# A change to a kernel

A Trainium2 kernel in Tile for eight cores. Each change is traced through the code before it is run; then its result is given, and at the end why.

## The inputs

From the reference program:

~~~python
kernel_name = 'mk_xattn_ffn_d2_seqx_r8_3f48c3'
~~~

The reference program's inputs, by name, type and shape, before any split over the cores:

~~~text
x: bfloat16 [16, 64, 512]
ctx_4096: bfloat16 [16, 64, 512]
L0_ffn_U1: bfloat16 [512, 128]
L0_ffn_V1: bfloat16 [128, 2752]
L0_ffn_U2: bfloat16 [1376, 128]
L0_ffn_V2: bfloat16 [128, 512]
L0_ffn_b1: bfloat16 [2752]
L0_ffn_b2: bfloat16 [512]
L1_xattn_Wq: bfloat16 [1536, 512]
L1_xattn_Wk: bfloat16 [384, 512]
L1_xattn_Wv: bfloat16 [384, 512]
L1_xattn_Wo: bfloat16 [512, 1536]
L1_ffn_gate_w: bfloat16 [16, 512]
L1_ffn_bias: bfloat16 [16]
L1_ffn_Wg: bfloat16 [16, 256, 512]
L1_ffn_Wu: bfloat16 [16, 256, 512]
L1_ffn_Wd: bfloat16 [16, 512, 256]
L1_ffn_Sg: bfloat16 [256, 512]
L1_ffn_Su: bfloat16 [256, 512]
L1_ffn_Sd: bfloat16 [512, 256]
~~~

## The kernel

This version passes the check below.

~~~python
from contextlib import ExitStack, nullcontext
from concourse import bass, mybir, masks
from concourse.libnrt import PhysicalAddress, logical_to_physical_core_id
from concourse.replica_groups import get_dma_mask_from_physical
F32 = mybir.dt.float32
F16 = mybir.dt.float16
BF = mybir.dt.bfloat16
ACTF = mybir.ActivationFunctionType
ALU = mybir.AluOpType
AX = mybir.AxisListType
P = 128
D = 512
INTER = 1376
NF = 11
HEADS = 16
HD = 96
NE = 16
HALF = D // 2
I32 = mybir.dt.int32
SURE = 9
DEEP = 12
EXTRA = 9
GROUPS = [list(range(8))]
def input_shard_spec():
    s = ("core_a", "core_b", "hbm")
    return {"x": (s, None, None), "ctx_4096": (s, None, None)}
def kernel(tc, ins, outs):
    nc = tc.nc
    ET = mybir.EngineType
    out = outs[0]
    V, S, G, T, SP = nc.vector, nc.scalar, nc.gpsimd, nc.tensor, nc.sync
    with tc.sbuf_pool(name="const", bufs=1) as cp, tc.sbuf_pool(name="wts", bufs=1) as wp, \
            tc.sbuf_pool(name="act", bufs=1) as ap, tc.sbuf_pool(name="moew", bufs=1) as mw, \
            tc.sbuf_pool(name="moea", bufs=2) as ma, tc.psum_pool(name="ps", bufs=1) as pp:
        def st(shape, dt, name):
            return ap.tile(shape, dt, name=name)
        def bank(name, shape=None, dt=F32):
            return pp.tile(shape or [P, 512], dt, name=name, tag=name)
        xb = st([P, D], BF, "xb")
        cb = st([P, D], BF, "cb")
        SP.dma_start(out=xb[:], in_=ins["x"][:, :, :].rearrange("b c n -> (b c) n"))
        S.dma_start(out=cb[:], in_=ins["ctx_4096"][:, :, :].rearrange("b c n -> (b c) n"))
        bias = cp.tile([P, NE], BF, name="bias")
        SP.dma_start(out=bias[:], in_=ins["L1_ffn_bias"][:].unsqueeze(0).to_broadcast([P, NE]))
        U1 = wp.tile([P, 4, P], BF, name="U1")
        SP.dma_start(out=U1[:], in_=ins["L0_ffn_U1"].rearrange("(k p) r -> p k r", p=P))
        WkT = wp.tile([P, 4, 384], BF, name="WkT")
        SP.dma_start_transpose(WkT[:], ins["L1_xattn_Wk"][:, :])
        b1r = cp.tile([2 * NF, P], BF, name="b1r")
        G.memset(b1r[:], 0.0)
        V1 = wp.tile([P, 2 * INTER + 32], BF, name="V1")
        G.memset(V1[:, 2 * INTER:2 * INTER + 32], 0.0)
        SP.dma_start(out=V1[:, 0:2 * INTER], in_=ins["L0_ffn_V1"][:, :])
        U2 = wp.tile([P, NF, P], BF, name="U2")
        SP.dma_start(out=U2[:, 0:10, :], in_=ins["L0_ffn_U2"][0:1280, :].rearrange("(k p) r -> p k r", p=P))
        SP.dma_start(out=U2[0:96, 10, :], in_=ins["L0_ffn_U2"][1280:INTER, :])
        b2 = cp.tile([1, D], BF, name="b2")
        SP.dma_start(out=b2[:], in_=ins["L0_ffn_b2"][:].unsqueeze(0))
        V2 = wp.tile([P, D], BF, name="V2")
        SP.dma_start(out=V2[:], in_=ins["L0_ffn_V2"][:, :])
        SP.dma_start(out=b1r[0:NF, :], in_=ins["L0_ffn_b1"][0:NF * P].rearrange("(j p) -> j p", p=P))
        SP.dma_start(out=b1r[NF:2 * NF - 1, :], in_=ins["L0_ffn_b1"][INTER:INTER + 10 * P].rearrange("(j p) -> j p", p=P))
        SP.dma_start(out=b1r[2 * NF - 1:2 * NF, 0:96], in_=ins["L0_ffn_b1"][INTER + 10 * P:2 * INTER].unsqueeze(0))
        WvT = wp.tile([P, 4, 384], BF, name="WvT")
        SP.dma_start_transpose(WvT[:], ins["L1_xattn_Wv"][:, :])
        WqT = wp.tile([P, 4, 1536], BF, name="WqT")
        SP.dma_start_transpose(WqT[:], ins["L1_xattn_Wq"][:, :])
        WoC = wp.tile([P, 12, D], BF, name="WoC")
        SP.dma_start_transpose(WoC[:], ins["L1_xattn_Wo"][:, :])
        WoT = wp.tile([P, HEADS, D], BF, name="WoT")
        def spread_wo():
            src = WoC[:].rearrange("p (g c) n -> p g c n", c=3)
            dst = WoT[:].rearrange("p (g h) n -> p g h n", h=4)
            for h in range(4):
                a, b = h * HD, (h + 1) * HD
                while a < b:
                    n = min(b, a - a % P + P) - a
                    SP.dma_start(out=dst[a - h * HD:a - h * HD + n, :, h, :], in_=src[a % P:a % P + n, :, a // P, :])
                    a += n
        iot = cp.tile([P, NE], F32, name="iot")
        G.iota(iot[:], pattern=[[1, NE]], base=0, channel_multiplier=0, allow_small_or_imprecise_dtypes=True)
        gwT = wp.tile([P, 4, NE], BF, name="gwT")
        SP.dma_start_transpose(gwT[:], ins["L1_ffn_gate_w"][:, :])
        def expert_w(s, g, u, d):
            if wts.get(s) is None:
                wts[s] = (mw.tile([P, 4, 512], BF, name="wgu%d" % (s + 1)), mw.tile([P, 2, D], BF, name="wd%d" % (s + 1)))
            wgu, wd = wts[s]
            SP.dma_start_transpose(wgu[:, :, 0:256], g)
            SP.dma_start_transpose(wgu[:, :, 256:512], u)
            SP.dma_start_transpose(wd[:], d)
            return wgu, wd
        idf = cp.tile([P, P], F32, name="idf")
        masks.make_identity(nc, idf[:])
        zw = cp.tile([P, D], BF, name="zw")
        V.memset(zw[:], 0.0)
        idb = cp.tile([P, P], BF, name="idb")
        G.tensor_copy(idb[:], idf[:])
        idh = cp.tile([P, P], F16, name="idh")
        G.tensor_copy(idh[:], idf[:])
        ones = cp.tile([1, P], BF, name="ones")
        G.memset(ones[:], 1.0)
        nhalf = cp.tile([P, 1], F32, name="nhalf")
        G.memset(nhalf[:], -0.5)
        bd = cp.tile([P, 16, 8], F32, name="bd")
        G.memset(bd[:], 1.0)
        warm0 = cp.tile([1, 1], F32, name="warm0")
        S.activation(warm0[:], zw[0:1, 0:1], ACTF.Exp)
        def keep_warm(bk, n):
            w = bank(bk)
            for i in range(n):
                T.matmul(w[:], zw[:, 0:P], zw[:], start=True, stop=True)
        def normalizer(bn, name, between):
            mv = st([P, 2], F32, name + "mv")
            ve = st([P, 1], F32, name + "ve")
            rs = st([P, 1], F32, name + "rs")
            V.bn_aggr(mv[:], bn)
            V.tensor_scalar(ve[:], mv[:, 1:2], 1e-5, None, ALU.add)
            G.tensor_tensor(rs[:], ve[:], nhalf[:], ALU.pow)
            between()
            return mv, rs
        def layernorm(x, name, between):
            bn = st([P, 2, 6], F32, name + "bn")
            nb = st([P, 1], F32, name + "nb")
            y = ap.tile([P, D], F32, name=name + "y", tag="lny")
            for i in range(2):
                V.bn_stats(bn[:, i, :], x[i][:])
            xs = ap.tile([P, HALF], F32, name=name + "xs", tag="lnxs")
            S.activation(xs[:], x[0][:], ACTF.Copy)
            mv, rs = normalizer(bn[:].rearrange("p a b -> p (a b)"), name, between)
            V.scalar_tensor_tensor(nb[:], mv[:, 0:1], -1.0, rs[:], ALU.mult, ALU.mult)
            V.tensor_scalar(y[:, 0:HALF], xs[:], mv[:, 0:1], rs[:, 0:1], ALU.subtract, ALU.mult)
            S.activation(y[:, HALF:D], x[1][:], ACTF.Identity, bias=nb[:, 0:1], scale=rs[:, 0:1])
            return y
        def transpose_f32(y, bks):
            for k in range(4):
                T.transpose(bks[k // 2][:, k % 2, :], y[:, k * P:(k + 1) * P], idf[:])
        def split(src, hi, lo):
            S.activation(hi, src, ACTF.Copy)
            V.tensor_tensor(lo, src, hi, ALU.subtract)
        def split2(bks, hi, lo):
            for j in range(2):
                split(bks[j][:], hi[:, 2 * j:2 * j + 2, :], lo[:, 2 * j:2 * j + 2, :])
        region = ExitStack()
        region.enter_context(tc.manual_schedule(engines={ET.PE, ET.DVE, ET.Activation, ET.Pool}))
        with nullcontext():
            mx = st([P, 1], F32, "mx")
            ek = st([P, D], F32, "ek")
            ks = st([P, 1], F32, "ks")
            kr = st([P, 1], F32, "kr")
            def key_max():
                V.tensor_reduce(mx[:], cb[:], AX.X, ALU.max, negate=True)
                S.activation(ek[:], cb[:], ACTF.Exp, bias=mx[:, 0:1], accum_out=ks[:])
            keep_warm("b7", 6)
            bf = st([P, NE], F32, "bf")
            G.tensor_copy(bf[:], bias[:])
            bn0 = st([P, 6], F32, "bn0")
            V.bn_stats(bn0[:], xb[:])
            mv0, rs0 = normalizer(bn0[:], "l0", key_max)
            y0 = ap.tile([P, D], F32, name="l0y", tag="lny")
            for c in (0, HALF):
                V.tensor_scalar(y0[:, c:c + HALF], xb[:, c:c + HALF], mv0[:, 0:1], rs0[:, 0:1], ALU.subtract, ALU.mult)
            rows = bf[:].unsqueeze(2).to_broadcast([P, NE, NE])
            cols = bf[:].unsqueeze(1).to_broadcast([P, NE, NE])
            rk = st([P, NE, NE], F32, "rk")
            oh = st([P, NE, NE], F32, "oh")
            G.affine_select(out=bd[:], in_=bd[:], compare_op=ALU.is_ge, fill=0.0, base=0, pattern=[[-8, 16], [0, 8]], channel_multiplier=1)
            G.affine_select(out=bd[:], in_=bd[:], compare_op=ALU.is_ge, fill=0.0, base=7, pattern=[[8, 16], [0, 8]], channel_multiplier=-1)
            U1f = wp.tile([P, 4, P], F32, name="U1f")
            G.tensor_copy(U1f[:], U1[:])
            V2f = wp.tile([P, D], F32, name="V2f")
            zz = cp.tile([P, NE], F32, name="zz")
            G.memset(zz[:], 0.0)
            pc = bank("b0", [P, 4, P], BF)
            for k in range(4):
                T.transpose(pc[:, k, :], cb[:, k * P:(k + 1) * P], idb[:])
            ctT = st([P, 4, P], BF, "ctT")
            S.activation(ctT[:], pc[:], ACTF.Copy)
            ctTf = ap.tile([P, 4, P], F32, name="ctTf", tag="wide0")
            S.activation(ctTf[:], pc[:], ACTF.Copy)
            pq = [bank(bk, [P, 2, P]) for bk in ("b4", "b5")]
            keep_warm("b7", 1)
            transpose_f32(y0, pq)
            gmx, qd, gs, gr, qn = [], [], [], [], []
            for j in range(2):
                gmx.append(st([P, 32], F32, "gmx%d" % j))
                qd.append(st([P, 32, 8], F32, "qd%d" % j))
                gs.append(st([P, 32], F32, "gs%d" % j))
                gr.append(st([P, 32], F32, "gr%d" % j))
                qn.append(st([P, 2, P], F32, "qn%d" % j))
                pqj = pq[j][:].rearrange("p k (g e) -> p (k g) e", e=8)
                V.tensor_reduce(gmx[j][:], pqj, AX.X, ALU.max)
                V.tensor_tensor(qd[j][:], pqj, gmx[j][:].unsqueeze(2).to_broadcast([P, 32, 8]), ALU.subtract)
                S.activation(qd[j][:], qd[j][:], ACTF.Exp)
            pe = [bank(bk, [P, 2, P]) for bk in ("b1", "b6")]
            transpose_f32(ek, pe)
            ekT = ap.tile([P, 4, P], F32, name="ekT", tag="wide1")
            for j in range(2):
                S.activation(ekT[:, 2 * j:2 * j + 2, :], pe[j][:], ACTF.Copy)
            x = [bank("b2", [P, HALF]), bank("b3", [P, HALF])]
            def add_to_x(lhsT, rhs, halves=(0, 1), start=False, stop=False):
                for i in halves:
                    T.matmul(x[i][:], lhsT, rhs[:, i * HALF:(i + 1) * HALF], start=start, stop=stop, skip_group_check=True)
            add_to_x(idb[:], xb[:], start=True)
            keep_warm("b7", 3)
            pqs = [bank(bk, [P, 2, P]) for bk in ("b0", "b4")]
            qs = st([P, D], F32, "qs")
            kvs = st([P, P], F32, "kvs")
            for j in range(2):
                V.tensor_reduce(gs[j][:], qd[j][:], AX.X, ALU.add)
            for j in range(2):
                V.reciprocal(gr[j][:], gs[j][:])
            for j in range(2):
                (G, V)[j].tensor_tensor(qn[j][:].rearrange("p k (g e) -> p (k g) e", e=8), qd[j][:], gr[j][:].unsqueeze(2).to_broadcast([P, 32, 8]), ALU.mult)
            U2f = wp.tile([P, NF, P], F32, name="U2f")
            G.tensor_copy(U2f[:, 0:10, :], U2[:, 0:10, :])
            G.tensor_copy(U2f[0:96, 10, :], U2[0:96, 10, :])
            V.reciprocal(kr[:], ks[:])
            pkv = bank("b7", [P, P])
            for k in range(4):
                T.matmul(pkv[:], ekT[:, k, :], ctTf[:, k, :], start=(k == 0), stop=(k == 3))
            V.scalar_tensor_tensor(kvs[:], pkv[:], kr[:, 0:1], bd[:].rearrange("p a b -> p (a b)"), ALU.mult, ALU.mult)
            for j in range(2):
                for k in range(2):
                    T.transpose(pqs[j][:, k, :], qn[j][:, k, :], idf[:])
                S.activation(qs[:, HALF * j:HALF * j + HALF], pqs[j][:].rearrange("p k c -> p (k c)"), ACTF.Copy)
            warm_silu = st([1, 1], F32, "warm_silu")
            S.activation(warm_silu[:], zw[0:1, 0:1], ACTF.Silu)
            keep_warm("b5", 1)
            add_to_x(kvs[:], qs[:], stop=True)
            pb = bank("b6", [P, 2 * NF], BF)
            T.transpose(pb[:], b1r[:], idb[0:2 * NF, 0:2 * NF])
            b1c = cp.tile([P, 2 * NF], F32, name="b1c")
            S.activation(b1c[:], pb[:], ACTF.Copy)
            V.tensor_tensor(rk[:], cols, rows, ALU.is_equal)
            G.affine_select(out=rk[:], in_=rk[:], compare_op=ALU.is_ge, fill=0.0, base=-1, pattern=[[1, NE], [-1, NE]], channel_multiplier=0)
            V.tensor_tensor(oh[:], cols, rows, ALU.is_gt)
        seli = st([1, NE + 1], I32, "seli")
        def expert_order():
            V.tensor_tensor(rk[:], rk[:], oh[:], ALU.add)
            rank = st([P, NE], F32, "rank")
            V.tensor_reduce(rank[:], rk[:], AX.X, ALU.add)
            V.tensor_tensor(oh[:], rank[:].unsqueeze(1).to_broadcast([P, NE, NE]), iot[:].unsqueeze(2).to_broadcast([P, NE, NE]), ALU.is_equal)
            sel = st([1, NE + 1], F32, "sel")
            b8 = st([1, 8], F32, "b8")
            V.max(b8[:], bf[0:1, :])
            V.tensor_tensor(rk[0:1], oh[0:1], iot[0:1].unsqueeze(1).to_broadcast([1, NE, NE]), ALU.mult)
            V.tensor_reduce(sel[:, 0:NE], rk[0:1], AX.X, ALU.add)
            can = st([1, NE], F32, "can")
            V.tensor_scalar(can[:], bf[0:1, :], 1.0, None, ALU.add)
            V.tensor_scalar(can[:], can[:], b8[:, 3:4], None, ALU.is_ge)
            V.tensor_reduce(sel[:, NE:NE + 1], can[:], AX.X, ALU.add)
            V.tensor_copy(seli[:], sel[:])
        wts = {EXTRA - 2 + i: (WoC[:, 6 * i:6 * i + 4, :], WoC[:, 6 * i + 4:6 * i + 6, :]) for i in range(2)}
        def load_shared():
            wts[-1] = expert_w(-1, ins["L1_ffn_Sg"][:, :], ins["L1_ffn_Su"][:, :], ins["L1_ffn_Sd"][:, :])
        def load_slot(s):
            e = nc.values_load(seli[0:1, s:s + 1], engines=[mybir.EngineType.SP], min_val=0, max_val=NE - 1)
            one = lambda w: ins[w][bass.ds(e, 1)].rearrange("o a b -> (o a) b")
            wts[s] = expert_w(s, one("L1_ffn_Wg"), one("L1_ffn_Wu"), one("L1_ffn_Wd"))
        tiles = [(0, 4), (4, 8), (8, 11)]
        scale = 1.0 / (96.0 ** 0.5)
        kT = st([HD, 4, 2, P], F32, "kT")
        vs = st([P, 2, 384], F16, "vs")
        with nullcontext():
            y1 = layernorm(x, "l1", lambda: None)
            G.tensor_copy(V2f[:], V2[:])
            expert_order()
            load_shared()
            spread_wo()
            for s in range(EXTRA):
                load_slot(s)
            keep_warm("b0", 6)
            ph = [bank("b4", [P, 2, P]), bank("b5", [P, 2, P])]
            hT = st([P, 4, P], F32, "hT1")
            transpose_f32(y1, ph)
            for j in range(2):
                S.activation(hT[:, 2 * j:2 * j + 2, :], ph[j][:], ACTF.Copy)
            add_to_x(ones[:], b2[:])
            pP = bank("b6", [P, P])[:]
            for k in range(4):
                T.matmul(pP, U1f[:, k, :], hT[:, k, :], start=(k == 0), stop=(k == 3))
            keep_warm("b0", 2)
            pgs = [bank("b%d" % (4 + n), [P, 4, P]) for n in range(3)]
            pus = [bank("b%d" % ((7 + n) % 8), [P, 4, P]) for n in range(3)]
            Ph = st([P, P], BF, "Ph")
            Pl = st([P, P], BF, "Pl")
            split(pP, Ph[:], Pl[:])
            aas = []
            for n, (j0, j1) in enumerate(tiles):
                for pp_, last in ((Ph, False), (Pl, True)):
                    for i, pt in ((0, pgs[n]), (1, pus[n])):
                        for j in range(j0, j1):
                            c = i * INTER + j * P
                            T.matmul(pt[:, j - j0, :], V1[:, c:c + P], pp_[:], start=(j == j0 and not last), stop=last, skip_group_check=True)
                m = j1 - j0
                sg = ma.tile([P, 4, P], F32, name="sg", tag="sg")
                aa = ap.tile([P, 4, P], F32, name="aa%d" % n, tag="wide%d" % n)
                for j in range(m):
                    S.activation(sg[:, j, :], pgs[n][:, j, :], ACTF.Silu, bias=b1c[:, j0 + j:j0 + j + 1])
                    V.scalar_tensor_tensor(aa[:, j, :], pus[n][:, j, :], b1c[:, NF + j0 + j:NF + j0 + j + 1], sg[:, j, :], ALU.add, ALU.mult)
                aas.append(aa)
            warm_exp = st([1, 1], F32, "warm_exp")
            S.activation(warm_exp[:], zw[0:1, 0:1], ACTF.Exp)
            pZ = bank("b4", [P, P])
            for n, (j0, j1) in enumerate(tiles):
                for j in range(j0, j1):
                    w = P if j < 10 else 96
                    T.matmul(pZ[:], U2f[0:w, j, :], aas[n][0:w, j - j0, :], start=(j == 0), stop=(j == NF - 1))
            Zf = st([P, P], F32, "Zf")
            V.tensor_copy(Zf[:], pZ[:])
            pkc = bank("b1", [HD, 4, P])
            for g in range(4):
                for k in range(4):
                    T.matmul(pkc[:, g, :], WkT[:, k, g * HD:(g + 1) * HD], ctT[:, k, :], start=(k == 0), stop=(k == 3))
                if g == 1:
                    add_to_x(Zf[:], V2f[:], stop=True)
            S.activation(kT[:, :, :, 0:64], pkc[:].rearrange("p g (b s) -> p g b s", b=2), ACTF.Copy)
            pvc = bank("b5", [P, 384])
            for k in range(4):
                T.matmul(pvc[:], ctT[:, k, :], WvT[:, k, :], start=(k == 0), stop=(k == 3))
            y2 = layernorm(x, "l2", lambda: None)
            keep_warm("b0", 2)
            ph2 = [bank("b6", [P, 2, P]), bank("b7", [P, 2, P])]
            transpose_f32(y2, ph2)
            h2h = st([P, 4, P], BF, "hTh")
            h2l = st([P, 4, P], BF, "hTl")
            split2(ph2, h2h, h2l)
        qT = st([HD, 4, 2, 4, 64], F32, "qT")
        def proj_k(g):
            pk = bank("b0", [HD, P])
            for src, k0 in ((h2h, 0), (h2l, 4)):
                for k in range(4):
                    T.matmul(pk[:], WkT[:, k, g * HD:(g + 1) * HD], src[:, k, :], start=(k0 + k == 0), stop=(k0 + k == 7))
            S.activation(kT[:, g, :, 64:128], pk[:].rearrange("p (b s) -> p b s", b=2), ACTF.Copy)
        def proj_q(g, kfirst=False):
            pq_ = bank("b%d" % (4 + g % 2), [HD, 4, P])
            for src, k0 in ((h2h, 0), (h2l, 4)):
                for i in range(4):
                    h = g * 4 + i
                    for k in range(4):
                        T.matmul(pq_[:, i, :], WqT[:, k, h * HD:(h + 1) * HD], src[:, k, :], start=(k0 + k + i == 0), stop=(k0 + k == 7), skip_group_check=True)
                if kfirst and k0 == 0:
                    proj_k(g)
            S.activation(qT[:, g].rearrange("p b i q -> p i b q"), pq_[:].rearrange("p i (b q) -> p i b q", b=2), ACTF.Copy, scale=scale)
        def vproj():
            pv = bank("b1", [P, 384])
            for k in range(4):
                T.matmul(pv[:], h2h[:, k, :], WvT[:, k, :], start=(k == 0), stop=False)
            for k in range(4):
                T.matmul(pv[:], h2l[:, k, :], WvT[:, k, :], start=False, stop=(k == 3))
            for b in range(2):
                S.activation(vs[64:128, b, :], pv[b * 64:(b + 1) * 64, :], ACTF.Copy)
        ats = {}
        pscs = {}
        def scores(g):
            if g < 3:
                psc = bank("b%d" % (6 + g % 2), [P, 4, P])
                pscs[g] = [psc[:, i, :] for i in range(4)], [psc[:, i:i + 2, :] for i in (0, 2)]
            else:
                pb = [bank(bk, [P, 2, P]) for bk in ("b7", "b6")]
                pscs[g] = [pb[i // 2][:, i % 2, :] for i in range(4)], [t[:] for t in pb]
            for b in range(2):
                for i in range(2):
                    T.matmul(pscs[g][0][b * 2 + i], qT[:, g, b, 2 * i:2 * i + 2, :], kT[:, g, b, :], start=True, stop=True)
        def softmax(g, mid=None):
            sm = ma.tile([P, 4], F32, name="sm", tag="sm")
            for b in range(2):
                V.tensor_reduce(sm[:, 2 * b:2 * b + 2], pscs[g][1][b], AX.X, ALU.max, negate=True)
            at = ap.tile([P, 4, P], F16, name="at%d" % g)
            ss = ma.tile([P, 4], F32, name="ss", tag="ss")
            for i in range(4):
                S.activation(at[:, i, :], pscs[g][0][i], ACTF.Exp, bias=sm[:, i:i + 1], accum_out=ss[:, i:i + 1])
            if mid:
                mid()
            for i in range(4):
                V.reciprocal(ss[:, i:i + 1], ss[:, i:i + 1])
                V.tensor_scalar(at[:, i, :], at[:, i, :], ss[:, i:i + 1], None, ALU.mult)
            ats[g] = at
        aTs, oTs = {}, {}
        def attn_t(g):
            aTs[g] = ma.tile([P, 4, P], F16, name="aT", tag="aT")
            if g < 3:
                pT = bank("b1", [P, 4, P], F16)
                for i in range(4):
                    T.transpose(pT[:, i, :], ats[g][:, i, :], idh[:])
                V.tensor_copy(aTs[g][:], pT[:])
            else:
                for b in range(2):
                    pT = bank(("b1", "b0")[b], [P, 2, P], F16)
                    for i in range(2):
                        T.transpose(pT[:, i, :], ats[g][:, 2 * b + i, :], idh[:])
                    dst = aTs[g][:, 2 * b:2 * b + 2, :]
                    if b:
                        V.tensor_copy(dst, pT[:])
                    else:
                        S.activation(dst, pT[:], ACTF.Copy)
        def attn_v(g):
            oTs[g] = ap.tile([HD, 4, P], F16, name="oT%d" % g)
            if g < 3:
                pav = bank("b%d" % (4 + (g + 1) % 2), [HD, 4, 2, 64])
                for b in range(2):
                    T.matmul(pav[:, :, b, :], vs[:, b, g * HD:(g + 1) * HD], aTs[g][:, 2 * b:2 * b + 2, :], start=True, stop=True)
                src = pav[:].rearrange("p h b q -> p h (b q)")
                S.activation(oTs[g][:], src, ACTF.Copy)
            else:
                for b in range(2):
                    pav = bank(("b4", "b5")[b], [HD, 4, 64])
                    T.matmul(pav[:], vs[:, b, g * HD:(g + 1) * HD], aTs[g][:, 2 * b:2 * b + 2, :], start=True, stop=True)
                    dst = oTs[g][:, :, 64 * b:64 * b + 64]
                    if b:
                        V.tensor_copy(dst, pav[:])
                    else:
                        S.activation(dst, pav[:], ACTF.Copy)
        def attn_o(g, halves=(0, 1), stop=False):
            for i in halves:
                for h in range(4):
                    add_to_x(oTs[g][:, h, :], WoT[0:HD, 4 * g + h, :], (i,), stop=(stop and h == 3))
        mine = [st([P, HALF], BF, "mine%d" % i) for i in range(2)]
        class Slot:
            pass
        def gate_up(s, ks=range(4), o=None, last=False):
            if o is None:
                o = Slot()
                o.wgu, o.wd = wts[s]
                o.pgu = [bank(bk, [P, 2, 1 if last else 2, P]) for bk in (("b0", "b6", "b7")[s % 3], "b3")[:1 + last]]
            for i, pt in enumerate(o.pgu):
                cs = (i, i + 2) if last else range(4)
                for k in ks:
                    for n, c in enumerate(cs):
                        T.matmul(pt[:].rearrange("p a b t -> p (a b) t")[:, n, :], o.wgu[:, k, c * P:(c + 1) * P], h3h[:, k, :], start=(k == 0 and n == 0), stop=(k == 3), skip_group_check=True)
            return o
        def glu(s, o):
            o.z = []
            for i, pt in enumerate(o.pgu):
                m = 2 // len(o.pgu)
                sl = ma.tile([P, m, P], F32, name="sl", tag="sl%d" % m)
                S.activation(sl[:], pt[:, 0], ACTF.Silu)
                z = ap.tile([P, m, P], BF, name="z", tag="z%d" % (s % 3) if m == 2 else "last%d_%d" % (s, i))
                V.tensor_tensor(z[:], pt[:, 1], sl[:], ALU.mult)
                o.z += [z[:, j, :] for j in range(m)]
        acc = [st([P, HALF], F32, "acc%d" % i) for i in range(2)]
        cws = st([P, NE], F32, "cws")
        halves = [slice(c * HALF, (c + 1) * HALF) for c in range(2)]
        def shared_down(o):
            for c in range(2):
                for i in range(2):
                    T.matmul(x[c][:], o.z[i], o.wd[:, i, halves[c]], start=False, stop=(i == 1), skip_group_check=True)
                S.activation(acc[c][:], x[c][:], ACTF.Copy)
        def down(s, o, last=False, banks=None):
            o.pd = [bank(bk, [P, HALF]) for bk in banks or (("b1", "b4"), ("b5", "b2"))[s % 2]]
            order = [(c, i) for i in range(2) for c in range(2)] if last else [(c, i) for c in range(2) for i in range(2)]
            for c, i in order:
                T.matmul(o.pd[c][:], o.z[i], o.wd[:, i, halves[c]], start=(i == 0), stop=(i == 1))
        def accumulate(s, o, dst, c):
            V.scalar_tensor_tensor(dst[c][:], o.pd[c][:], cws[:, s:s + 1], acc[c][:], ALU.mult, ALU.add)
        def experts(slots, begun=None, more=None):
            live = {}
            slots = list(slots)
            n = len(slots)
            def finish(d):
                o = live[d]
                down(slots[d], o, banks=[("b0", "b6", "b7")[(slots[d] + i) % 3] for i in (2, 0)] if d == n - 2 else None)
                accumulate(slots[d], o, acc, 0)
                if d == n - 2:
                    return
                scaled = ma.tile([P, HALF], F32, name="scaled", tag="scaled")
                S.activation(scaled[:], o.pd[1][:], ACTF.Copy, scale=cws[:, slots[d]:slots[d] + 1])
                G.tensor_tensor(acc[1][:], acc[1][:], scaled[:], ALU.add)
            if more:
                down(*more)
                for c in range(2):
                    accumulate(*more, acc, c)
            for t, s in enumerate(slots):
                if s >= EXTRA:
                    wts[s] = wts[s - EXTRA]
                    load_slot(s)
                if t == n - 1:
                    for d in range(max(t - 3, 0) if n < 4 else t - 2, t):
                        finish(d)
                live[t] = begun if begun and t == 0 else gate_up(s, last=(t == n - 1))
                glu(s, live[t])
                if 2 <= t < n - 1:
                    finish(t - 2)
            accumulate(slots[n - 2], live[n - 2], acc, 1)
            down(slots[n - 1], live[n - 1], True)
            for c in range(2):
                accumulate(slots[n - 1], live[n - 1], mine, c)
            return slots[n - 1], live[n - 1]
        counts = []
        def load_count():
            counts.append(nc.values_load(seli[0:1, NE:NE + 1], engines=[ET.PE, ET.Activation, ET.DVE, ET.SP, ET.Pool], min_val=0, max_val=NE))
        with nullcontext():
            proj_q(0, True)
            for b in range(2):
                S.activation(vs[0:64, b, :], pvc[b * 64:(b + 1) * 64, :], ACTF.Copy)
            vproj()
            scores(0)
            softmax(0)
            proj_k(1)
            proj_q(1)
            proj_k(2)
            attn_t(0)
            scores(1)
            attn_v(0)
            softmax(1)
            proj_q(2)
            proj_k(3)
            attn_t(1)
            scores(2)
            attn_v(1)
            softmax(2)
            proj_q(3)
            attn_o(0, (0,))
            attn_t(2)
            scores(3)
            softmax(3, lambda: attn_v(2))
            attn_o(0, (1,))
            attn_o(1)
            attn_t(3)
            attn_o(2, (0,))
            attn_v(3)
            attn_o(2, (1,))
            attn_o(3, stop=True)
            warm_silu2 = st([1, 1], F32, "warm_silu2")
            S.activation(warm_silu2[:], zw[0:1, 0:1], ACTF.Silu)
            keep_warm("b6", 6)
            y3 = layernorm(x, "l3", load_count)
            ph3 = [bank("b4", [P, 2, P]), bank("b5", [P, 2, P])]
            transpose_f32(y3, ph3)
            h3h = st([P, 4, P], BF, "hTh")
            h3l = st([P, 4, P], BF, "hTl")
            split2(ph3, h3h, h3l)
            plg = bank("b1", [P, NE])
            def logits(src, k0, ks):
                for k in ks:
                    T.matmul(plg[:], src[:, k, :], gwT[:, k, :], start=(k0 + k == 0), stop=(k0 + k == 7))
            logits(h3h, 0, (0, 1))
            shared = gate_up(-1, (0, 1))
            logits(h3h, 0, (2, 3))
            logits(h3l, 4, range(4))
            gate_up(-1, (2, 3), shared)
            t16 = st([P, NE], F32, "t16")
            S.activation(t16[:], plg[:], ACTF.Tanh, scale=0.5)
            sc16 = st([P, NE], F32, "sc16")
            V.tensor_scalar(sc16[:], t16[:], 0.5, 0.5, ALU.mult, ALU.add)
            V.tensor_tensor(sc16[:], sc16[:], bias[:], ALU.add)
            m8 = st([P, 8], F32, "m8")
            V.max(m8[:], sc16[:])
            gt = st([P, NE], F32, "gt")
            ngt = st([P, 1], F32, "ngt")
            V.tensor_scalar(gt[:], sc16[:], m8[:, 3:4], None, ALU.is_gt, ALU.add, accum_out=ngt[:])
            eq = st([P, NE], F32, "eq")
            V.tensor_scalar(eq[:], sc16[:], m8[:, 3:4], None, ALU.is_equal)
            glu(-1, shared)
            cs = st([P, NE], F32, "cs")
            V.tensor_tensor_scan(cs[:], eq[:], zz[:], ngt[:, 0:1], ALU.add, ALU.add)
            ws = st([P, 1], F32, "ws")
            V.tensor_reduce(ws[:], m8[:, 0:4], AX.X, ALU.add)
            V.tensor_scalar(ws[:], ws[:], 1e-20, None, ALU.add)
            slot0 = gate_up(0)
            shared_down(shared)
            wr = st([P, 1], F32, "wr")
            V.reciprocal(wr[:], ws[:])
            V.scalar_tensor_tensor(cs[:], cs[:], 4.0, eq[:], ALU.is_le, ALU.mult)
            V.tensor_tensor(cs[:], cs[:], gt[:], ALU.add)
            cw = st([P, NE], F32, "cw")
            V.scalar_tensor_tensor(cw[:], cs[:], wr[:, 0:1], sc16[:], ALU.mult, ALU.mult)
            G.tensor_tensor(rk[:], oh[:], cw[:].unsqueeze(1).to_broadcast([P, NE, NE]), ALU.mult)
            V.tensor_reduce(cws[:], rk[:], AX.X, ALU.add)
            done = experts(range(SURE), slot0)
        region.close()
        count = counts[0]
        with tc.If(count > SURE, preferred_fallthrough_block=False):
            deep = experts(range(SURE, DEEP), more=done)
            with tc.If(count > DEEP, preferred_fallthrough_block=False):
                experts(range(DEEP, NE), more=deep)
        every = [st([P, 7, HALF], BF, "every%d" % i) for i in range(2)]
        full = out[:, :, :].rearrange("(r b) c n -> (b c) r n", r=8)
        with tc.collective(replica_groups=GROUPS, shared_outs=[e[:] for e in every], sems=2) as cc:
            for arm in tc.SwitchCoreId([ET.Pool, ET.SP]):
                rank = arm.logical % 8
                home = [PhysicalAddress.from_phys(logical_to_physical_core_id(arm.logical - rank + r, arm.node_id_4), node_id=arm.node_id_4) for r in range(8)]
                mask = [get_dma_mask_from_physical(home[r].phys, home[0].phys) for r in range(8)]
                if rank:
                    for i, recv in enumerate(cc.sems):
                        cc.remote_dma(every[i][:, rank - 1, :], mine[i][:], remote_sem=recv, pid=home[0].pnc, routing_id=home[0].rid, dma_engine_mask=mask[rank])
                else:
                    cc.wait_entry_barrier(synchronizes=[e[:] for e in every])
                    cols = [slice(i * HALF, (i + 1) * HALF) for i in range(2)]
                    for i in range(2):
                        SP.dma_start(out=full[:, 0, cols[i]], in_=mine[i][:])
                    for i, recv in enumerate(cc.sems):
                        cc.wait_inc(recv, sum(m.bit_count() for m in mask[1:]), acquire=[every[i][:]])
                        SP.dma_start(out=full[:, 1:8, cols[i]], in_=every[i][:])
~~~

## The check

Each version is built for the chip and then run in the instruction-level simulator with its race detector on. The run must end, and the outputs must be finite and agree with the reference within bounds. A version can fail by a data race, a semaphore race, a deadlock, NaN or inf, wrong values, a read of memory that it has not written, or a refusal by the build. The simulator fills memory that was never written with NaN and refuses most reads of bytes that still belong to an earlier tile. Tile gives a tile its slot at its first write; tiles of one tag take their slots in the order in which the code first writes them, while other ready work may be reordered; a deadlock over slots is found when the kernel is built. The race detector takes semaphore waits and drains, with what follows from them, as order. Queue order serves between TensorE's matmuls and transposes, except in the row-tile case below; on another engine it does not order a compute instruction's write after an earlier compute instruction's read, whatever the distance. It also counts as data races, when nothing orders them, two engines on one PSUM bank and 32-partition quadrant, reads included; two matmuls from different row tiles of one tiling mode into one bank and quadrant; and two Pool instructions in which different Q7 cores both read or both write the same 16 partitions, the cores being counted from each operand's start partition. A wait on an engine's compute instruction covers its earlier compute instructions. Most reads of SBUF or PSUM bytes last written under another tensor's name are refused, padding included.

## Change 1, to the kernel above

~~~diff
--- before.py
+++ after.py
@@ -20,6 +20,7 @@
 SURE = 9
 DEEP = 12
 EXTRA = 9
+FUSED = 3
 GROUPS = [list(range(8))]
 def input_shard_spec():
     s = ("core_a", "core_b", "hbm")
@@ -440,6 +441,7 @@
                 o.z += [z[:, j, :] for j in range(m)]
         acc = [st([P, HALF], F32, "acc%d" % i) for i in range(2)]
         cws = st([P, NE], F32, "cws")
+        cwb = st([P, FUSED, P], F32, "cwb")
         halves = [slice(c * HALF, (c + 1) * HALF) for c in range(2)]
         def shared_down(o):
             for c in range(2):
@@ -467,9 +469,7 @@
                 S.activation(scaled[:], o.pd[1][:], ACTF.Copy, scale=cws[:, slots[d]:slots[d] + 1])
                 G.tensor_tensor(acc[1][:], acc[1][:], scaled[:], ALU.add)
             if more:
-                down(*more)
-                for c in range(2):
-                    accumulate(*more, acc, c)
+                more()
             for t, s in enumerate(slots):
                 if s >= EXTRA:
                     wts[s] = wts[s - EXTRA]
@@ -485,7 +485,83 @@
             down(slots[n - 1], live[n - 1], True)
             for c in range(2):
                 accumulate(slots[n - 1], live[n - 1], mine, c)
-            return slots[n - 1], live[n - 1]
+            def redo():
+                down(slots[n - 1], live[n - 1])
+                for c in range(2):
+                    accumulate(slots[n - 1], live[n - 1], acc, c)
+            return redo
+        def token_weights():
+            diag = st([P, FUSED, P], F16, "diag")
+            G.tensor_tensor(diag[:], idh[:].unsqueeze(1).to_broadcast([P, FUSED, P]), cws[:, SURE - FUSED:SURE].unsqueeze(2).to_broadcast([P, FUSED, P]), ALU.mult)
+            return diag
+        def spread_weights(diag):
+            pw = bank("b3", [P, FUSED, P])
+            T.matmul(pw[:], onh[:], diag[:], start=True, stop=True)
+            S.activation(cwb[:], pw[:], ACTF.Copy)
+        def sure_experts(slot0):
+            live = {}
+            fused = range(SURE - FUSED, SURE)
+            def finish(s):
+                o = live[s]
+                down(s, o)
+                accumulate(s, o, acc, 0)
+                scaled = ma.tile([P, HALF], F32, name="scaled", tag="scaled")
+                S.activation(scaled[:], o.pd[1][:], ACTF.Copy, scale=cws[:, s:s + 1])
+                G.tensor_tensor(acc[1][:], acc[1][:], scaled[:], ALU.add)
+            def weighted_glu(s, o, between):
+                w = cwb[:, s - fused[0]:s - fused[0] + 1, :].to_broadcast([P, 2, P])
+                sl = ma.tile([P, 2, P], F32, name="sl", tag="sl2")
+                S.activation(sl[:], o.pgu[0][:, 0], ACTF.Silu)
+                slw = ma.tile([P, 2, P], F32, name="slw", tag="slw")
+                G.tensor_tensor(slw[:], sl[:], w, ALU.mult)
+                between()
+                z = ap.tile([P, 2, P], BF, name="z", tag="z%d" % (s % 3))
+                o.z = [z[:, j, :] for j in range(2)]
+                return lambda: V.tensor_tensor(z[:], o.pgu[0][:, 1], slw[:], ALU.mult)
+            def weighted_last(s, o, between):
+                w = cwb[:, s - fused[0]:s - fused[0] + 1, :]
+                o.z = []
+                for i, pt in enumerate(o.pgu):
+                    sl = ma.tile([P, 1, P], F32, name="sl", tag="sl1")
+                    S.activation(sl[:], pt[:, 0], ACTF.Silu)
+                    uw = ma.tile([P, 1, P], F32, name="uw", tag="uw")
+                    V.tensor_tensor(uw[:], pt[:, 1], w, ALU.mult)
+                    if i == 0:
+                        between()
+                    z = ap.tile([P, 1, P], BF, name="z", tag="last%d_%d" % (s, i))
+                    V.tensor_tensor(z[:], uw[:], sl[:], ALU.mult)
+                    o.z.append(z[:, 0, :])
+            def fused_down():
+                pd = [bank(bk, [P, HALF]) for bk in ("b1", "b4")]
+                steps = [(s, c, i) for s in fused for c in range(2) for i in range(2)]
+                for s, c, i in steps:
+                    o = live[s]
+                    T.matmul(pd[c][:], o.z[i], o.wd[:, i, halves[c]], start=(s == fused[0] and i == 0), stop=(s == SURE - 1 and i == 1))
+                return pd
+            for s in range(SURE):
+                live[s] = gate_up(s, last=(s == SURE - 1)) if s else slot0
+                if s < fused[0]:
+                    glu(s, live[s])
+                    if s >= 2:
+                        finish(s - 2)
+                elif s < SURE - 1:
+                    pending = weighted_glu(s, live[s], lambda: finish(s - 2) if s - 2 < fused[0] else None)
+                    if s < SURE - 2:
+                        pending()
+                else:
+                    weighted_last(s, live[s], pending)
+                if s == 1:
+                    diag = token_weights()
+                if s == 3:
+                    spread_weights(diag)
+            pd = fused_down()
+            for c in range(2):
+                V.tensor_tensor(mine[c][:], acc[c][:], pd[c][:], ALU.add)
+            def redo():
+                pd = fused_down()
+                for c in range(2):
+                    V.tensor_tensor(acc[c][:], acc[c][:], pd[c][:], ALU.add)
+            return redo
         counts = []
         def load_count():
             counts.append(nc.values_load(seli[0:1, NE:NE + 1], engines=[ET.PE, ET.Activation, ET.DVE, ET.SP, ET.Pool], min_val=0, max_val=NE))
@@ -523,6 +599,8 @@
             attn_o(3, stop=True)
             warm_silu2 = st([1, 1], F32, "warm_silu2")
             S.activation(warm_silu2[:], zw[0:1, 0:1], ACTF.Silu)
+            onh = st([P, P], F16, "onh")
+            G.memset(onh[:], 1.0)
             keep_warm("b6", 6)
             y3 = layernorm(x, "l3", load_count)
             ph3 = [bank("b4", [P, 2, P]), bank("b5", [P, 2, P])]
@@ -567,7 +645,7 @@
             V.scalar_tensor_tensor(cw[:], cs[:], wr[:, 0:1], sc16[:], ALU.mult, ALU.mult)
             G.tensor_tensor(rk[:], oh[:], cw[:].unsqueeze(1).to_broadcast([P, NE, NE]), ALU.mult)
             V.tensor_reduce(cws[:], rk[:], AX.X, ALU.add)
-            done = experts(range(SURE), slot0)
+            done = sure_experts(slot0)
         region.close()
         count = counts[0]
         with tc.If(count > SURE, preferred_fallthrough_block=False):
~~~

### Trace

1. The diff, hunk by hunk.
 - `FUSED = 3` is a new constant.
 - `cwb` is a new F32 tile [P, 3, 128] in `ap`.
 - `experts` now calls `more()`, and returns a `redo` closure over `down` and `accumulate` into `acc`.
 - `token_weights` adds `diag` (F16 [P, 3, 128], Pool). `spread_weights` adds a matmul into bank b3 and an Activation copy to `cwb`.
 - `sure_experts` replaces `experts(range(SURE), slot0)`. It has new tags `slw` and `uw` in `ma`; tags `z0`..`z2`, `last8_*`, `sl1`, `sl2`, `scaled` are reused. Slots 6, 7, 8 accumulate together in b1 and b4.
 - `onh` is an F16 [P, 128] of ones, set by Pool.
 - The call site takes `sure_experts(slot0)`.

2. Is the weight algebra right? `T.matmul(pw[:], onh[:], diag[:], ...)` gives pw[m, f, t] = sum over k of 1 * diag[k, f, t]. Since `diag` is `idh` times `cws[:, 6:9]`, only k = t remains, so pw[m, f, t] = cws[t, 6+f] on every partition m. The gate outputs hold inter-channels on partitions and tokens on the free axis, since `h3h` is the moving operand. Multiplying by `cwb[:, s-6, :]` therefore scales each token. Indices run 0 for s=6, 1 for s=7, 2 for s=8, within the three rows. Scaling z per token before a linear down projection equals scaling after it.

3. Precision: `cws` passes through F16, a relative error near 2^-11, below the rounding of z to BF that exists anyway. Unselected tokens have weight 0 and stay 0. The sums over six terms stay in fp32 PSUM. No value difference of note arises.

4. Operand legality.
 - `diag` on Pool: inputs `idh` and `cws` and the output are in SBUF; dtypes F16 and F32 mix under a multiply. The Trainium skill describes the ordinary elementwise path as fp32 and names no such restriction.
 - `pw` is 384 fp32 = 1536 bytes, inside one 2 KiB bank, with 384 moving columns (at most 512).
 - `slw` on Pool reads `sl` and `cwb`, both SBUF, so Pool touches no PSUM.
 - `V.tensor_tensor(z[:], o.pgu[0][:, 1], slw[:], ...)` and the `uw` product have one PSUM input each. So does `acc[c]` plus `pd[c]`.
 - Shapes: slots 6 and 7 broadcast [P, 1, 128] to [P, 2, 128]; slot 8 keeps [P, 1, 128], matching `pt[:, 1]` of the [P, 2, 1, P] bank.

5. Is everything written before its first read? `onh` is memset before `layernorm(x, "l3", ...)`, and the closure is called much later. `cws` is reduced just before `sure_experts`. `diag` is bound at s=1 and used at s=3. `cwb` is filled at the end of trip 3 and first read by `slw` at s=6. All 384 columns on 128 partitions are covered.

6. Banks, first trips. Slot 0 sits in b0, slot 1 in b6, slot 2 in b7 (the shared gate tile, -1 % 3 = 2, was read by `glu(-1, shared)`). s=2: `finish(0)` uses b1 and b4; `plg` and `ph3` are read by then. s=3: gate in b0, `finish(1)` in b5 and b2; x[0] was last read by the copy in `shared_down`. Does `pw` in b3 meet x[1]? That same copy ends x[1], and it precedes on Activation; the tile slot makes the matmul wait for it.

7. Middle and last trips. s=4: b6, `finish(2)` b1/b4. s=5: b7, `finish(3)` b5/b2. s=6: b0, `finish(4)` b1/b4. s=7: b6, `finish(5)` b5/b2. s=8: b7 and b3; b7's earlier tile (slot 5) was read by `glu`, and b3's `pw` was read by the copy to `cwb`. `fused_down` takes b1 and b4, last read by the `finish(4)` accumulate and scaled copy.

8. Does the deferred z of slot 7 make a cycle? Its product is issued on Vector after `uw` of slot 8, which needs gate 8. PE order is gate 7, down 5, gate 8, then `fused_down`. Gate 8 needs b7 and b3, neither held by slot 7. So PE reaches gate 8 without z7, Vector then writes z7, and `fused_down` follows. The acyclic order is closed by `pending` running inside `weighted_last`, before `pd = fused_down()`.

9. At s=6, Pool runs `slw` then the slot 4 add. `slw` needs `sl` and `cwb` only; the add needs `scaled` from Activation, after down 4. Activation issues silu 6 first. No engine waits on something queued behind it. `scaled` has two slots, and the add of slot 2 is ahead on Pool.

10. Tags of z. z0: 0, 3, 6, and slot 6 writes after down 3 at s=5. z1: 1, 4, 7, and z7 writes after down 4 at s=6. z2: shared, 2, 5. The tiles of slots 6 and 7 survive to `fused_down`, since slot 8 uses `last8_0` and `last8_1`.

11. Accumulation flags. For c=0, start at (s=6, i=0); five further matmuls without start; stop at (8, i=1). The same for c=1 in b4. The two groups lie in different banks, so neither start clears the other's bits. `mine` is `acc` (shared plus slots 0..5) plus slots 6..8: nine slots, each once.

12. The redo under `tc.If(count > SURE...)`. `acc` there still holds slots 0..5, because the main path wrote only `mine`. `fused_down` again reads z6, z7, z8 and wd of slots 6, 7, 8. Is any overwritten? `more()` precedes the loop; `load_slot(9)` to `load_slot(11)` target `wts[0]`..`wts[2]`, not 6..8. Slot 9 then writes tag z0, after the PE read in redo; slot 10 writes z1 likewise. These two tiles are first written outside the If and last read inside it, with the slot reused inside; the printed lines show the order, and how the builder places the release is not printed. In the nested If, `deep` replays `down(11, ...)` into `acc`, equivalent to the old `down(*more)`.

13. Races. All new Pool operands start at partition 0, so each core keeps its own partitions. Vector's read of `acc` for `mine` followed by its write in `redo` is a write after a read that Tile tracks on a named tile. New PSUM readers go through tracked tiles of single-bank tags.

14. Space. Growth is 1536 + 768 + 256 + 2048 (`slw`, two slots) + 1024 (`uw`) = 5632 bytes. The whole: `wp` 67392, `cp` about 4400, `mw` 8 x 6144 = 49152, `ma` 11392, `ap` about 66100, near 198400 before and 204100 after. Against about 208 KiB (212992) nearly 9 KiB remains.

15. Weighing. Values, bank order, slot order and space all close. The riskiest new access is the redo's read of z6 and z7 inside the If, where tags z0 and z1 are taken again; `more()` standing before the slot loop closes it. The mixed F16/F32 Pool product is a smaller doubt. The forecast is that the version passes.

Verdict before the run: it passes the check (chance of passing: 79 in 100).

### Result

The version deadlocked.

~~~text
concourse.bass_interp.DeadlockException: Deadlock detected!
Tile z_1465 (needed by I-1466, InstTensorTensor from kernel.py::440) is waiting for a slot of tag 'z0' of pool 'act' (bufs=1); all of that tag's slots are held by z_1334.
Tile z_1499 (needed by I-1500, InstTensorTensor from kernel.py::440) is waiting for a slot of tag 'z1' of pool 'act' (bufs=1); all of that tag's slots are held by z_1367.
If the tiles on a line above must be live at the same time, raise bufs= for their tag or give some of them another tag.
Core 0, ins I-1516, InstMatmult from kernel.py::455 deadlocked waiting for instruction I-1466, InstTensorTensor from kernel.py::440 to complete in instruction I-1516
Core 0, ins I-1517, InstMatmult from kernel.py::455 deadlocked waiting for instruction I-1466, InstTensorTensor from kernel.py::440 to complete in instruction I-1517
Core 0, ins I-1517, InstMatmult from kernel.py::455 deadlocked waiting for instruction I-1516, InstMatmult from kernel.py::455 to start in instruction I-1517
Core 0, ins I-1519, InstMatmult from kernel.py::455 deadlocked waiting for instruction I-1518, InstMatmult from kernel.py::455 to start in instruction I-1519
Core 0, ins I-1520, InstTensorScalarPtr from kernel.py::457 deadlocked waiting for instruction I-1517, InstMatmult from kernel.py::455 to complete in instruction I-1520
Core 0, ins I-1522, InstActivation from kernel.py::469 deadlocked waiting for instruction I-1519, InstMatmult from kernel.py::455 to complete in instruction I-1522
Core 0, ins I-1523, InstTensorTensor from kernel.py::470 deadlocked waiting for instruction I-1522, InstActivation from kernel.py::469 to complete in instruction I-1523
Core 0, ins I-1526, InstMatmult from kernel.py::455 deadlocked waiti
~~~

## Trying a fix

The message says that z_1465, written by I-1466, waits for tag `z0`, held by z_1334, and z_1499, written by I-1500, for `z1`, held by z_1367. The writers come from `glu` for slots 9 and 10 inside `tc.If(count > SURE, ...)`; the holders are the tiles of slots 6 and 7, tagged by `tag="z%d" % (s % 3)` in `weighted_glu`. They are first written outside the If and last read by `fused_down()` in `redo`, inside it. The likely placement of their release is after the If, which cannot end before slots 9 and 10 run. The matmuls I-1516 and I-1517 wait behind them; the message is cut after I-1526. The repair can keep these two tiles off the tags reused inside. Tags of their own do so and keep the fused redo; slot 8 already has `last8_0` and `last8_1`.

~~~diff
--- before.py
+++ after.py
@@ -516,5 +516,5 @@
                 G.tensor_tensor(slw[:], sl[:], w, ALU.mult)
                 between()
-                z = ap.tile([P, 2, P], BF, name="z", tag="z%d" % (s % 3))
+                z = ap.tile([P, 2, P], BF, name="z", tag="fused%d" % s)
                 o.z = [z[:, j, :] for j in range(2)]
                 return lambda: V.tensor_tensor(z[:], o.pgu[0][:, 1], slw[:], ALU.mult)
~~~

Tags `fused6` and `fused7` have one tile each, so nothing inside the If waits for them. `z0` and `z1` were last taken by slots 3 and 4, whose reads end before the If. The new tags add 1024 bytes, about 205100 of about 208 KiB. Weights, `acc` and the banks need no second mend. The remaining doubt is a race or value fault that the deadlock hid, which weighs less than the closed cycle. Chance of passing: 86 in 100.

The patched version passed the check.

The run confirms that separate tags for the z tiles of slots 6 and 7 end the deadlock, and that no second fault hid behind it under this check; the patched version was not run on a chip. The patch cures the fault for the check and keeps the fused accumulation and its `redo`. It costs 1024 bytes per partition. Where exactly the builder places the release is not shown by the run.

## Why change 1 failed

The deciding rule is that a tile written before a `tc.If` and read inside it does not give its slot back within the block, even where the reads come first in code. That the release falls outside the If is likely, and fits the way conditional blocks are scheduled, each as a discrete unit.

In the kernel before the change, `more` in the outer If replayed only slot 8, whose z tiles carry `last8_0` and `last8_1`, tags never taken again.

On a chip. The build stops while the instructions are being ordered, so no program exists and nothing reaches a chip.

The trace in hindsight. Step 12 reached the place. It said of slots 6 and 7 that they are "first written outside the If and last read inside it, with the slot reused inside". It then left the release open, and step 15 closed it by "`more()` standing before the slot loop". That treats code order of reads as proof that a slot comes free inside the block, which was assumed. So the sentence of step 12 that slot 9 "then writes tag z0" and slot 10 z1 "likewise" does not hold, since neither write can start, and in step 15 the slot order does not close.

The printed code gave the warning. Of its z tiles the old kernel carried only `last8_*` into the outer If, and `experts` reuses `z0` and `z1` at slots 9 and 10.

Step 10 stops at the first `fused_down`, while the lifetimes run on into `redo`. The space terms of step 14 for `wp` and `mw` recount correctly. The trace named no second fault, and the patched version met none.

To carry over. When a change makes code inside a `tc.If` read a tile written before it, check whether the block also takes that tile's tag again. With `bufs=1`, earlier reads in the block do not free the slot there.
